# A change to a kernel

A Trainium2 kernel in raw Bass. Each change is traced through the code before it is run; then its result is given, and at the end why.

## The inputs

From the reference program:

~~~python
kernel_name = 'mk_xattn_ffn_d2_seqx_r4_d69b72'
~~~

The reference program's inputs, by name, type and shape:

~~~text
x: float32 [2, 512, 1024]
ctx_4096: float32 [2, 1024, 1024]
mask_SxS2_bk0: bool [512, 1024]
L0_xattn_w_q: float32 [1024, 1024]
L0_xattn_w_k: float32 [256, 1024]
L0_xattn_w_v: float32 [256, 1024]
L0_xattn_w_out: float32 [1024, 1024]
L0_ffn_W_base: float32 [1024, 1024]
L0_ffn_b_base: float32 [1024]
L0_ffn_enc0: float32 [32, 1024]
L0_ffn_enc1: float32 [8, 1024]
L0_ffn_coefs0: float32 [3, 1024, 32]
L0_ffn_coefs1: float32 [3, 1024, 8]
L0_ffn_mask0: bool [3, 1024, 32]
L0_ffn_mask1: bool [3, 1024, 8]
L1_xattn_x1_scale: float32 [1]
L1_xattn_x1_zp: float32 [1]
L1_xattn_x2_scale: float32 [1]
L1_xattn_x2_zp: float32 [1]
L1_ffn_W_res: float32 [16, 1024]
L1_ffn_W_pre: float32 [4, 1024]
L1_ffn_W_post: float32 [4, 1024]
L1_ffn_H_res_base: float32 [4, 4]
L1_ffn_H_pre_base: float32 [4]
L1_ffn_H_post_base: float32 [4]
L1_ffn_gate: float32 [1]
L1_ffn_W_branch: float32 [256, 256]
~~~

## The kernel

This version passes the check below. Parts that the changes do not touch are left out, as marked.

~~~python
from contextlib import ExitStack
import numpy as np
import concourse.bass as bass
import concourse.mybir as mybir
F32 = mybir.dt.float32
F32R = mybir.dt.float32r
BF16 = mybir.dt.bfloat16
U8 = mybir.dt.uint8
ALU = mybir.AluOpType
ACT = mybir.ActivationFunctionType
AX = mybir.AxisListType
ds = bass.ds
P = 128
B, S, D = 2, 512, 1024
S2 = 1024
TOK = B * S
NT = TOK // P
KT = D // P
HEADS, GROUPS, DH = 32, 8, 32
HPG = HEADS // GROUPS
BG = B * GROUPS
KVT = GROUPS * DH // P
QT = S // P
NK = S2 // P
HALF = 512
# ... lines 26 to 32 left out
STREAMS, CH = 4, 256
# ... lines 34 to 45 left out
class Handover:
    def __init__(self, nc, right, stack):
# ... lines 48 to 54 left out
        self.mk8 = self.XS[:, NT - 1, :].bitcast(U8).rearrange("p (t k) -> p t k", t=QT)
# ... lines 56 to 60 left out
    def store_last(self, sp, KHd, KLd):
        rows, cols = slice((B * KVT - 1) * P, B * KVT * P), slice(HALF, S2)
        sp.dma_start(KHd[rows, cols], self.oh[:, 1, :].bitcast(F32)).then_inc(self.stored[1], 16)
        sp.dma_start(KLd[rows, cols], self.ol[:, 1, :].bitcast(F32)).then_inc(self.stored[1], 16)
# ... lines 65 to 74 left out
def stage_a(nc, ident, hand, x, ctx_in, ctxT, mask, w_q, w_k, w_v, quant, QHd, QLd, KHd, KLd, Vd, Q2d):
    with ExitStack() as stack:
# ... lines 77 to 169 left out
        def _(sp):
# ... lines 171 to 194 left out
            def store(m):
                sp.wait_ge(mm_free, m + 1 + 4)
                src, r = weights(m // 2)
                if src is w_q:
                    row = slice(r * P + m % 2 * (GROUPS * P), r * P + m % 2 * (GROUPS * P) + P)
                    hi_dst, lo_dst = (d.rearrange("a r q -> (a r) q")[row, :] for d in (QHd, QLd))
                else:
                    b = int(m >= M_K1)
                    rows = slice(b * GROUPS * DH + r * P, b * GROUPS * DH + (r + 1) * P)
                    cols = slice(m % 2 * HALF, (m % 2 + 1) * HALF)
                    hi_dst, lo_dst = KHd[rows, cols], KLd[rows, cols]
                sp.dma_start(hi_dst, oh[:, m % 2, :].bitcast(F32)).then_inc(stored[m % 2], 16)
                sp.dma_start(lo_dst, ol[:, m % 2, :].bitcast(F32)).then_inc(stored[m % 2], 16)
# ... lines 208 to 225 left out
            for m in range(2):
                store(m)
            load_w(4)
            for m in range(2, 4):
                store(m)
# ... lines 231 to 239 left out
            for t in range(KT):
# ... lines 241 to 244 left out
                store(M_Q + 2 * t)
                store_q2(t)
                store(M_Q + 2 * t + 1)
# ... lines 248 to 256 left out
            for c in range(KT, 2 * KT):
# ... lines 258 to 260 left out
                if m == M_LAST + 1:
                    store(M_LAST)
                store_q2(c)
                if m < M_V1:
                    store(m)
# ... lines 266 to 574 left out
class LastUnit:
# ... lines 576 to 588 left out
    def weigh(self, pe, kts):
        UQ = 2 * P
        pe.wait_ge(self.kept[kts[0] // (NK // 2)], BG * QT * HPG)
# ... lines 592 to 597 left out
    def spread(self, pe, ident):
        pe.wait_ge(self.rec_ready, 2 * BG)
        pe.wait_ge(self.O_kept, BG)
        for qt in range(QT):
# ... lines 602 to 609 left out
    def spread_out(self, pool, u):
        n = QT * HPG
# ... lines 612 to 621 left out
    def store(self, sp, AOd):
        sp.wait_ge(self.AO_ready, BG)
        sp.dma_start(AOd[BG - 1], self.AOs[:, 1, :]).then_inc(self.stored[1], 16)
    def wait_stores(self, engine):
        engine.wait_ge(self.stored[0], 16 * (BG // 2))
        engine.wait_ge(self.stored[1], 16 * (BG // 2) + 16)
def stage_b(nc, ident, hand, QHd, QLd, KHd, KLd, Vd, AOd, early, start_early_loads, end):
    with ExitStack() as stack:
# ... lines 630 to 633 left out
        STEPS = QT * HPG
# ... lines 635 to 645 left out
        mbias = sb("b_mbias", [P, QT, S2], BF16)
        Qs, Ks, Vs, mk8 = hand.Qs, hand.Ks, hand.Vs, hand.mk8
        wide = hand.oh[:, 0, :].bitcast(F32).rearrange("p (t n) -> p t n", t=QT)
# ... lines 649 to 671 left out
        def _(sp):
            def store(bg, u):
                sp.wait_ge(AO_ready, bg + 1)
                sp.dma_start(AOd[ds(bg, 1)].rearrange("a p q -> p (a q)"), AOs[:, u, :]).then_inc(stored[u], 16)
# ... lines 676 to 681 left out
            with sp.Fori(0, BG // 2 - 1) as it:
                for u in range(2):
# ... lines 684 to 687 left out
                    store(it * 2 + u, u)
# ... lines 689 to 692 left out
            store(BG - 2, 0)
        @block.tensor
        def _(pe):
# ... lines 696 to 717 left out
            def spread_rec(it, u):
                pe.wait_ge(rec_ready, it * 4 + 2 * u)
                pe.wait_ge(O_kept, it * 2 + u)
                for qt in range(QT):
# ... lines 722 to 757 left out
        def _(act):
            def exponentials(it, k, first=False):
                if first and k == 1:
                    act.wait_ge(hand.v_stored, 16 * B)
                if first and k == PR - 1:
                    act.wait_ge(gp_ready, QT - 1)
# ... lines 764 to 852 left out
        def _(pool):
# ... lines 854 to 856 left out
            for qt in range(1, QT):
# ... lines 858 to 862 left out
            pool.wait_ge(gp_ready, QT)
# ... lines 864 to 870 left out
class EarlyLoads:
    def __init__(self, nc, stack, XR):
        self.XR = XR
        self.src = stack.enter_context(nc.sbuf_tensor("c_src", [P, 2, D], F32))
        self.wst = stack.enter_context(nc.sbuf_tensor("c_wst", [P, 2, D], F32))
# ... lines 876 to 878 left out
    def start(self, sp, w_out, W_base):
        for h in range(2):
            ks = slice(h * (KT // 2), (h + 1) * (KT // 2))
            sp.dma_start(self.XR[:, ks, :], w_out[h * (D // 2):(h + 1) * (D // 2), :].rearrange(
# ... lines 883 to 885 left out
    def load_attention(self, sp, AOd, t):
        b, qt = divmod(t, QT)
# ... lines 888 to 890 left out
class QuantLoads:
# ... lines 892 to 897 left out
    def start(self, sp, quant, Q2d):
        for i in range(4):
            sp.dma_start(self.par[:, i:i + 1], quant[i].partition_broadcast(P)).then_inc(self.par_in, 16)
        for b in range(B):
            rows = Q2d[b * S2:(b + 1) * S2, :].rearrange("(k p) n -> p k n", p=P)
            sp.dma_start(self.q2[:, b * NK:(b + 1) * NK, :], rows).then_inc(self.q2_in[b], 16)
class TailLoads:
    NL = STREAMS * STREAMS + 2 * STREAMS
    def __init__(self, nc, stack, at):
# ... lines 907 to 910 left out
        self.wb = sb("e_wb", [P, CH // P, CH], 4 * KB)
# ... lines 912 to 926 left out
class Streams:
    def __init__(self, nc, stack):
# ... lines 929 to 934 left out
        self.XN = nc.alloc_sbuf_tensor_at("XN", [P, NT, D], F32, offset=nc.sbuf_base)
def stage_cd(nc, ident, XR, streams, right, early, late, tail_in, x, W_base, b_base, AOd, quant, Q2d, enc0, enc1, coefs0, coefs1, mask0,
            mask1, fourier, end, sems):
    with ExitStack() as stack:
# ... lines 939 to 944 left out
        rstd, nmr, meansq, rowterm, LG, XN = (streams.rstd, streams.nmr, streams.meansq, streams.rowterm, streams.LG,
                                              streams.XN)
# ... lines 947 to 972 left out
        LG_GROUPS = ((0, QT), (QT, NT - 2), (NT - 2, NT))
# ... lines 974 to 1080 left out
        def slot(t):
            return slice(t % QT * P, (t % QT + 1) * P)
# ... lines 1083 to 1087 left out
        def _(sp):
# ... lines 1089 to 1097 left out
            end.store(sp, AOd)
# ... lines 1099 to 1101 left out
            sp.dma_start(XR[:, 0, :], x[0:P, :]).then_inc(x_in[0], 16)
            sp.dma_start(XR[:, 1:NT, :], x[P:TOK, :].rearrange("(t p) n -> p t n", p=P)).then_inc(x_in[1], 16)
# ... lines 1104 to 1119 left out
            for i in range(1, NT):
                if i - 1 in END:
                    load_base(END[i - 1])
                if i + 3 == QT:
# ... lines 1124 to 1135 left out
        def _(pe):
            def turn(dst_slot, rows, done):
                for k in range(KT):
                    last = pe.transpose(psT[:, dst_slot, k, :], rows[:, k * P:(k + 1) * P], ident[:])
# ... lines 1140 to 1224 left out
            def product_q(t):
# ... lines 1226 to 1230 left out
                for n in range(2):
                    cols = slice(n * HALF, (n + 1) * HALF)
                    for k in range(KT):
                        mm = pe.matmul(psM[:, t % 2, cols], q1T[:, t % 2, k, :], q2[:, t // QT * NK + k, cols],
# ... lines 1235 to 1245 left out
            def turn_x(t):
# ... lines 1247 to 1251 left out
                for k in range(KT):
                    last = pe.transpose(psX(t)[:, k, :], XR[:, t, k * P:(k + 1) * P], ident[:])
                last.then_inc(x_turned, 1)
            def logits(g):
# ... lines 1256 to 1264 left out
                first = a % QT * P
# ... lines 1266 to 1293 left out
            for t in range(NT):
# ... lines 1295 to 1299 left out
                if t == QT + 1:
# ... lines 1301 to 1311 left out
        def _(act):
# ... lines 1313 to 1317 left out
            def norm(t, u, turned_count):
# ... lines 1319 to 1321 left out
                act.activation(src[:, u, :].rearrange("p (a n) -> p a n", a=1), XR[:, ds(t, 1), :], ACT.Identity,
# ... lines 1323 to 1336 left out
            for k in range(KT):
                act.wait_ge(wo_in[k // (KT // 2)], 16)
                act.activation(WOh[:, k, :], XR[:, k, :], ACT.Copy).then_inc(wo_hi, 1)
# ... lines 1340 to 1379 left out
            def scale_y(t):
# ... lines 1381 to 1383 left out
                act.activation(y[:, t % 2, :], XR[:, t, :], ACT.Relu, bias=qbias[:, t:t + 1], scale=qscale[:, t:t + 1]
# ... lines 1385 to 1401 left out
            def keep_x(t):
                act.wait_ge(x_turned, t + 1)
                if t == QT:
                    act.wait_ge(logits_mm, 1)
                rows = slice(0, KT // 2 if t == NT - 1 else KT)
                act.copy(xT[:, rows, slot(t)], psX(t)[:, rows, :]).then_inc(x_kept, 1)
# ... lines 1408 to 1425 left out
            for t in range(NT):
                if 1 < t + 1 < NT:
                    keep_q(t + 1)
                if t == QT + 2:
# ... lines 1430 to 1444 left out
        def _(dve):
# ... lines 1446 to 1467 left out
            def residual(t, u, tiles_before):
                row = XR[:, ds(t, 1), :].rearrange("p a n -> p (a n)")
# ... lines 1470 to 1492 left out
            def add_update(t):
                rows = wst[:, t % 2, :].rearrange("p (k n) -> p k n", k=KT)
                dve.wait_ge(lowrank, t + 1)
                dve.wait_ge(w_in[t % 2], 16 * (t // 2 + 1))
                dve.tensor_tensor(rows, psT[:, 0, :, :], rows, ALU.add).then_inc(w_added, 1)
# ... lines 1498 to 1504 left out
            for k in range(KT):
                lo_part(WOl[:, k, :], XR[:, k, :], WOh[:, k, :], wo_hi, k + 2, wo_split)
# ... lines 1507 to 1568 left out
            def combine(t):
                row = XR[:, t, :]
# ... lines 1571 to 1645 left out
        def _(pool):
# ... lines 1647 to 1652 left out
            with pool.Fori(0, NT) as t:
                row = XR[:, ds(t, 1), :].rearrange("p a n -> p (a n)")
                pool.wait_ge(normed, t + 1)
                pool.tensor_tensor(row, row, wst[:, 0, :], ALU.add).then_inc(biased, 1)
            for t in range(NT):
                pool.wait_ge(scaled, t + 1)
                pool.wait_ge(col_ready, t // QT + 1)
# ... lines 1660 to 1663 left out
                pool.tensor_tensor(XR[:, t, :], XR[:, t, :], colterm[:, t // QT, :], ALU.add).then_inc(corrected, 1)
# ... lines 1665 to 1669 left out
def stage_e(nc, ident, XR, streams, tail, out):
    with ExitStack() as stack:
        def sb(name, shape, dt=F32):
            return stack.enter_context(nc.sbuf_tensor(name, shape, dt))
        def sem(name):
            return stack.enter_context(nc.semaphore(name))
        NL = tail.NL
        NR = STREAMS * STREAMS
        ROUNDS = (7, 21, 21)
        NEAR = 4
        assert 1 + sum(ROUNDS) == SINK_ITERS
        CHAINS = 2
        CHT = CH // P
        wb, base, gt, par_in = tail.wb, tail.base, tail.gt, tail.par_in
        LG, XN, rowterm, rstd, nmr = streams.LG, streams.XN, streams.rowterm, streams.rstd, streams.nmr
        sb("e_below", [P, NT, D])
        TG = P // STREAMS
        QB = 7
        NQ = 2 * NT
        gi = sb("e_gi", [P, STREAMS, STREAMS])
        lift = sb("e_lift", [P, 2])
        soft2 = sb("e_soft2", [P, NT, 2, 2])
        mx = sb("e_mx", [P, NT, 2])
        hp = sb("e_hp", [P, NT, 2 * STREAMS])
        sums = sb("e_sums", [P, 2 * NT + 1])
        hinv = sb("e_hinv", [P, 2 * NT + 1])
        hs = sums[:, 0:2 * NT].rearrange("p (t g n) -> p t g n", g=2, n=1)
        gp = hinv[:, 2 * NT:2 * NT + 1]
        Z = sb("e_Z", [P, NT, STREAMS, STREAMS])
        zx = sb("e_zx", [P, NT, STREAMS])
        zc = sb("e_zc", [P, NT, STREAMS])
        E0 = sb("e_E0", [P, NT, STREAMS, STREAMS])
        M = sb("e_M", [P, NT, STREAMS, STREAMS])
        MT = sb("e_MT", [P, NT, STREAMS, STREAMS])
        T = sb("e_T", [P, NT, STREAMS, STREAMS])
        ra = sb("e_ra", [P, NT, STREAMS])
        cb = sb("e_cb", [P, NT, STREAMS])
        H = sb("e_H", [P, NT, NR])
        xpT = sb("e_xpT", [P, 2, CHT, P])
        yp = sb("e_yp", [P, 2, D])
        dp = sb("e_dp", [P, 2, STREAMS, P])
        XNg = sb("e_XNg", [P, NT, STREAMS, CH])
        block_ident = sb("e_block_ident", [P, TG])
        row_g = sb("e_row_g", [P, STREAMS, NT])
        Hd = sb("e_Hd", [P, NT, STREAMS, STREAMS, TG])
        psT = stack.enter_context(nc.psum_tensor("e_psT", [P, 2, KT, P], F32))
        psP2 = stack.enter_context(nc.psum_tensor("e_psP", [P, 2, HALF], F32))
        psY2 = stack.enter_context(nc.psum_tensor("e_psY", [P, 2, HALF], F32))
        psP = [psP2[:, u, 0:CH].rearrange("p (k n) -> p k n", k=CHT) for u in range(2)]
        psY = psY2[:, 0, 0:CH]
        psT_flat = psT[:].rearrange("p u k n -> p (u k n)")
        psZ = [psT_flat[:, q * HALF:(q + 1) * HALF] for q in range(4)] + [psP2[:, u, :] for u in range(2)] + [psY2[:, 0, :]]
        psH = psY2[:, 1, 0:STREAMS * NT * STREAMS].rearrange("p (g t i) -> p g t i", g=STREAMS, t=NT)
        psR = psY2[:, 1, HALF - STREAMS * NT:HALF].rearrange("p (g t) -> p g t", g=STREAMS)
        assert len(psZ) == QB
        setup = sem("e_setup")
        gate_step = sem("e_gate_step")
        lg = sem("e_lg")
        exps = sem("e_exps")
        soft_step = sem("e_soft_step")
        chain = sem("e_chain")
        sink = sem("e_sink")
        pre_spread = sem("e_pre_spread")
        pre_mm = sem("e_pre_mm")
        pre_kept = sem("e_pre_kept")
        branch = sem("e_branch")
        post_scaled = sem("e_post_scaled")
        post_mm = sem("e_post_mm")
        post_added = sem("e_post_added")
        spread = sem("e_spread")
        streams_in = sem("e_streams_in")
        mixed_pe = sem("e_mixed_pe")
        rows_added = sem("e_rows_added")
        rows_kept = sem("e_rows_kept")
        out_done = sem("e_out_done")
        block = stack.enter_context(nc.Block())
        def group(g):
            return slice(g * TG, (g + 1) * TG)
        def stream(n):
            return slice(n * CH, (n + 1) * CH)
# ... lines 1750 to 1755 stand in the diff
            else:
                engine.wait_ge(rows_added, q + 1 - QB)
        def psD(u):
# ... lines 1759 to 1784 stand in the diff
            def pre_stream(t):
                pe.wait_ge(pre_spread, t + 1)
                if t >= 2:
                    pe.wait_ge(pre_kept, t - 1)
                for k in range(CHT):
                    for n in range(STREAMS):
                        last = pe.matmul(psP[t % 2][:, k, :], XN[:, t, n * CH + k * P:n * CH + (k + 1) * P],
                                         dp[:, t % 2, n, :], start=(n == 0), stop=(n == STREAMS - 1))
                last.then_inc(pre_mm, 1)
            def branch_product(t):
                pe.wait_ge(pre_kept, t + 1)
                if t:
                    pe.wait_ge(post_scaled, t)
                for k in range(CHT):
                    last = pe.matmul(psY, xpT[:, t % 2, k, :], wb[:, k, :], start=(k == 0), stop=(k == CHT - 1))
                last.then_inc(branch, 1)
            def post_sum(t):
                if t >= 2:
                    pe.wait_ge(post_added, t - 1)
                def part(g, rows, first):
                    for i in range(STREAMS):
                        last = pe.matmul(psD(t % 2)[group(i), g * CH:(g + 1) * CH], ident[:, group(g)], rows[:, stream(i)],
                                         start=first, stop=not first)
                    return last
                for g in range(0, STREAMS, 2):
                    part(g, XR[:, t, :], True)
                pe.wait_ge(post_scaled, t + 1)
                for g in range(0, STREAMS, 2):
                    part(g, yp[:, t % 2, :], False)
                    part(g + 1, XR[:, t, :], True)
                    last = part(g + 1, yp[:, t % 2, :], False)
                last.then_inc(post_mm, 1)
            for g in range(STREAMS):
                for i in range(STREAMS):
                    last = pe.matmul(psR[group(i), g, :], ident[:, group(g)], rowterm[:], start=True, stop=True)
            last.then_inc(spread, 1)
            pre_stream(0)
            for t in range(NT):
                branch_product(t)
                if t + 1 < NT:
                    pre_stream(t + 1)
                post_sum(t)
            pe.wait_ge(post_added, NT)
# ... lines 1828 to 1834 stand in the diff
                for n in range(STREAMS):
                    last = pe.matmul(psH[group(n), g, :, :], ident[:, group(g)], by_stream[:, n, :, :], start=True, stop=True)
            last.then_inc(spread, 1)
            for q in range(NQ):
                t, u = divmod(q, 2)
                if u == 0:
                    pe.wait_ge(sink, t + 3)
                if q >= QB:
                    wait_half(pe, q - QB)
                for g in (2 * u, 2 * u + 1):
                    last = pe.matmul(psZ[q % QB][:, g % 2 * CH:(g % 2 + 1) * CH],
                                     Hd[:, t, g, :, :].rearrange("p i r -> p (i r)"), XNg[:, t, g, :],
                                     start=(q >= QB), stop=(q >= QB or g % 2 == 1))
                last.then_inc(mixed_pe, 1)
        @block.scalar
        def _(act):
            act.wait_ge(setup, 2)
            act.wait_ge(lg, 2)
            act.activation(E0[:], Z[:], ACT.Exp, bias=lift[:, 1:2]).then_inc(exps, 1)
            act.wait_ge(lg, 4)
            act.activation(MT[:], T[:].rearrange("p t i j -> p t j i"), ACT.Exp, bias=lift[:, 0:1]).then_inc(exps, 1)
            act.activation(M[:], T[:], ACT.Exp, bias=lift[:, 0:1]).then_inc(exps, 1)
            act.wait_ge(soft_step, 1)
            act.activation(hp[:], LG[:, :, NR:NL], ACT.Exp).then_inc(exps, 1)
            def pre_diagonals(t):
                act.activation(XN[:, t, :], XR[:, t, :], ACT.Identity, bias=nmr[:, t:t + 1], scale=rstd[:, t:t + 1])
                if t >= 2:
                    act.wait_ge(pre_mm, t - 1)
                for n in range(STREAMS):
                    last = act.activation(dp[:, t % 2, n, :], ident[:], ACT.Copy, scale=hp[:, t, n:n + 1])
                last.then_inc(pre_spread, 1)
            def keep_pre(t):
                act.wait_ge(pre_mm, t + 1)
                if t >= 2:
                    act.wait_ge(branch, t - 1)
                act.copy(xpT[:, t % 2, :, :], psP[t % 2]).then_inc(pre_kept, 1)
            def post_scale(t):
                act.wait_ge(branch, t + 1)
                if t >= 2:
                    act.wait_ge(post_mm, t - 1)
                for n in range(STREAMS):
                    last = act.activation(yp[:, t % 2, n * CH:(n + 1) * CH], psY, ACT.Copy,
                                          scale=hp[:, t, STREAMS + n:STREAMS + n + 1])
                last.then_inc(post_scaled, 1)
            def keep_sum(t):
                act.wait_ge(post_mm, t + 1)
                for g in range(STREAMS):
                    cols = slice(g * CH, (g + 1) * CH)
                    last = act.activation(XR[:, t, cols], psD(t % 2)[:, cols], ACT.Identity, bias=row_g[:, g, t:t + 1])
                last.then_inc(post_added, 1)
            act.wait_ge(spread, 1)
            act.copy(row_g[:], psR).then_inc(exps, 1)
            act.wait_ge(exps, 5)
            act.wait_ge(soft_step, 4)
            pre_diagonals(0)
            keep_pre(0)
            pre_diagonals(1)
            for t in range(NT):
                post_scale(t)
                if t + 1 < NT:
                    keep_pre(t + 1)
                if t + 2 < NT:
                    pre_diagonals(t + 2)
                keep_sum(t)
# ... lines 1899 to 1904 stand in the diff
            def over(a, n):
                return a.unsqueeze(a.ndim).to_broadcast(list(a.shape) + [n])
            dve.wait_ge(par_in, 80)
            Zl = LG[:, :, 0:NR].rearrange("p t (i j) -> p t i j", i=STREAMS)
            dve.tensor_reduce(zx[:], Zl, AX.X, ALU.max).then_inc(lg, 1)
            dve.wait_ge(lg, 1)
            dve.tensor_tensor(Z[:], Zl, over(zx[:], STREAMS), ALU.subtract).then_inc(lg, 1)
            dve.wait_ge(lg, 2)
            by_col = "p t i j -> p t j i"
            dve.tensor_reduce(zc[:], Z[:].rearrange(by_col), AX.X, ALU.max).then_inc(lg, 1)
            dve.wait_ge(lg, 3)
            dve.tensor_tensor(T[:], Z[:], zc[:].unsqueeze(2).to_broadcast([P, NT, STREAMS, STREAMS]), ALU.subtract
                              ).then_inc(lg, 1)
            dve.wait_ge(exps, 1)
            dve.tensor_reduce(zx[:], E0[:], AX.X, ALU.add).then_inc(lg, 1)
            dve.wait_ge(lg, 5)
            dve.reciprocal(ra[:], zx[:]).then_inc(lg, 1)
            dve.tensor_reduce(mx[:], LG[:, :, NR:NL].rearrange("p t (g n) -> p t g n", g=2), AX.X, ALU.max
                              ).then_inc(lg, 1)
            dve.tensor_reduce(block_ident[:], ident[:].rearrange("p (n r) -> p r n", n=STREAMS), AX.X, ALU.add
                              ).then_inc(lg, 1)
            dve.wait_ge(lg, 6)
            dve.wait_ge(exps, 3)
            cuts = [NT * c // CHAINS for c in range(CHAINS + 1)]
            groups = [(c, slice(cuts[c], cuts[c + 1])) for c in range(CHAINS)]
            def times(n, axis, factor, out, src):
                for c, g in groups:
                    f = factor[:, g, :].unsqueeze(axis).to_broadcast([P, g.stop - g.start, STREAMS, STREAMS])
                    dve.wait_ge(chain, n + c)
                    dve.tensor_tensor(out[:, g], src[:, g], f, ALU.mult).then_inc(chain, 1)
            def inverse_sum(n, out):
                for c, g in groups:
                    dve.wait_ge(chain, n + c)
                    dve.tensor_reduce(zx[:, g, :], T[:, g], AX.X, ALU.add).then_inc(chain, 1)
                for c, g in groups:
                    dve.wait_ge(chain, n + (CHAINS + c))
                    dve.reciprocal(out[:, g, :], zx[:, g, :]).then_inc(chain, 1)
            def row_step(n):
                times(n, 2, cb, T, M)
                inverse_sum(n + CHAINS, ra)
            def col_step(n):
                times(n, 2, ra, T, MT)
                inverse_sum(n + CHAINS, cb)
            STEP = 3 * CHAINS
            col_step(1)
            def iterations(rounds, n, near=None):
                for i in range(rounds):
                    if near is not None and i == rounds - NEAR:
                        dve.sem_inc(near, 1)
                    row_step(n + i * 2 * STEP)
                    col_step(n + i * 2 * STEP + STEP)
                return n + rounds * 2 * STEP
            n = STEP + 1
            n = iterations(ROUNDS[0], n)
            dve.wait_ge(soft_step, 3)
            dve.wait_ge(gate_step, 1)
            dve.reciprocal(hinv[:], sums[:]).then_inc(lg, 1)
            n = iterations(ROUNDS[1], n)
            times(n, 3, ra, M, M)
            for c, g in groups:
                dve.wait_ge(chain, n + CHAINS + c)
                dve.tensor_scalar(cb[:, g, :], cb[:, g, :], float(np.exp(LIFT)), None, ALU.mult).then_inc(chain, 1)
            times(n + 2 * CHAINS, 2, cb, M, M)
            for c, g in groups:
                dve.wait_ge(chain, n + 3 * CHAINS + c)
                dve.tensor_copy(MT[:, g], M[:, g].rearrange(by_col)).then_inc(chain, 1)
            for c, g in groups:
                dve.wait_ge(chain, n + 4 * CHAINS + c)
                dve.memset(cb[:, g, :], float(np.exp(-LIFT / 2))).then_inc(chain, 1)
            n += 5 * CHAINS
            n = iterations(ROUNDS[2], n, sink)
            times(n, 3, ra, T, M)
            times(n + CHAINS, 2, cb, T, T)
            dve.wait_ge(chain, n + (3 * CHAINS - 1))
            dve.wait_ge(gate_step, 3)
            Hv = H[:]
            Tf = T[:].rearrange("p t i j -> p t (i j)")
            dve.scalar_tensor_tensor(out=Hv, in0=Tf, scalar=gp,
                                     in1=gi[:].rearrange("p i j -> p (i j)").unsqueeze(1).to_broadcast([P, NT, NR]),
                                     op0=ALU.mult, op1=ALU.add).then_inc(sink, 1)
            dve.wait_ge(spread, 2)
            dve.wait_ge(lg, 9)
            for t in range(NT):
                dve.tensor_tensor(Hd[:, t], psH[:, :, t, :].unsqueeze(3).to_broadcast([P, STREAMS, STREAMS, TG]),
                                  block_ident[:].unsqueeze(1).unsqueeze(1).to_broadcast([P, STREAMS, STREAMS, TG]),
# ... lines 1990 to 2035 left out
def program(nc, x, ctx_in, ctxT, mask, w_q, w_k, w_v, w_out, W_base, b_base, enc0, enc1, coefs0, coefs1, mask0, mask1,
# ... lines 2037 to 2045 left out
    with nc.sbuf_tensor("ident", [P, P], F32) as ident, ExitStack() as right, ExitStack() as sems:
        hand = Handover(nc, right, sems)
        stage_a(nc, ident, hand, x, ctx_in, ctxT, mask, w_q, w_k, w_v, quant, QHd, QLd, KHd, KLd, Vd, Q2d)
        with nc.sbuf_tensor("XR", [P, NT, D], F32) as XR, ExitStack() as kept:
            streams = Streams(nc, kept)
            with ExitStack() as stack:
                early = EarlyLoads(nc, stack, XR)
# ... lines 2053 to 2056 left out
                tail = stage_cd(nc, ident, XR, streams, right, early, late,
                                (W_res, W_pre, W_post, H_res_base, H_pre_base, H_post_base, gate, W_branch), x, W_base,
                                b_base, AOd, quant, Q2d, enc0, enc1, coefs0, coefs1, mask0, mask1, fourier, end, sems)
            stage_e(nc, ident, XR, streams, tail, out)
# ... lines 2061 to 2088 left out
~~~

## The check

Each version is built for the chip and then run in the instruction-level simulator with its race detector on. The run must end, and the outputs must be finite and agree with the reference within bounds. A version can fail by a data race, a semaphore race, a deadlock, NaN or inf, wrong values, a read of memory that it has not written, or a refusal by the build. The simulator fills memory that was never written with NaN and refuses most reads of bytes that still belong to an earlier tile.

## Change 1, to the kernel above

~~~diff
--- before.py
+++ after.py
@@ -1750,6 +1750,10 @@
         def kept_half(q):
             t, u = divmod(q, 2)
             return XR[:, t, u * HALF:(u + 1) * HALF]
+        def store(engine, t, tiles, i):
+            rows = out[t * P:(t + tiles) * P, stream(i)].rearrange("(g r) c -> r g c", r=TG)
+            engine.dma_start(rows, XR[group(i), t:t + tiles, :].rearrange("r t (g c) -> r (t g) c", c=CH)
+                             ).then_inc(out_done, 16)
         def wait_half(engine, q):
             if q < QB:
                 engine.wait_ge(rows_kept, q + 1)
@@ -1759,26 +1763,24 @@
             return psT[:, u, :, :].rearrange("p k n -> p (k n)")
         @block.sync
         def _(sp):
-            for t in range(0, NT, 2):
-                sp.wait_ge(pre_spread, t + 2)
+            for t in range(0, NT, QT):
+                sp.wait_ge(pre_spread, t + QT)
                 for n in range(STREAMS):
                     for g in range(STREAMS):
-                        sp.dma_start(XNg[group(n), t:t + 2, g, :], XN[group(g), t:t + 2, stream(n)]
+                        sp.dma_start(XNg[group(n), t:t + QT, g, :], XN[group(g), t:t + QT, stream(n)]
                                      ).then_inc(streams_in, 16)
-            def store(t, g0, gn):
-                rows = out[t * P + g0 * TG:t * P + (g0 + gn) * TG, :]
-                for i in range(STREAMS):
-                    sp.dma_start(rows[:, stream(i)].rearrange("(g r) c -> r g c", g=gn),
-                                 XR[group(i), t, g0 * CH:(g0 + gn) * CH].rearrange("r (g c) -> r g c", g=gn)
-                                 ).then_inc(out_done, 16)
-            for t in range(NT - 1):
-                wait_half(sp, 2 * t)
-                wait_half(sp, 2 * t + 1)
-                store(t, 0, STREAMS)
-            for u in range(2):
-                wait_half(sp, 2 * (NT - 1) + u)
-                store(NT - 1, 2 * u, 2)
-            sp.wait_ge(out_done, 16 * STREAMS * (NT + 1))
+            for t in range(0, NT, 2):
+                both = t < QT
+                if not both:
+                    wait_half(sp, 2 * t + 1)
+                    for i in range(2):
+                        store(sp, t, 1, i)
+                if both:
+                    wait_half(sp, 2 * t + 2)
+                wait_half(sp, 2 * t + 3)
+                for i in range(STREAMS if both else 2):
+                    store(sp, t if both else t + 1, 1 + both, i)
+            sp.wait_ge(out_done, 16 * (2 * STREAMS + STREAMS * QT))
         @block.tensor
         def _(pe):
             pe.wait_ge(par_in, 80)
@@ -1828,7 +1830,7 @@
             pe.wait_ge(sink, 1)
             for q in range(QB):
                 pe.matmul(psZ[q], ident[:], kept_half(q), start=True, stop=False)
-            pe.wait_ge(streams_in, 16 * STREAMS * STREAMS * (NT // 2))
+            pe.wait_ge(streams_in, 16 * STREAMS * STREAMS * (NT // QT))
             pe.wait_ge(sink, 2)
             by_stream = H[:].rearrange("p t (i n) -> p n t i", n=STREAMS)
             for g in range(STREAMS):
@@ -1899,6 +1901,10 @@
             for q in range(QB):
                 act.wait_ge(mixed_pe, q + 1)
                 act.copy(kept_half(q), psZ[q]).then_inc(rows_kept, 1)
+            for t in range(QT, NT):
+                wait_half(act, 2 * t + 1)
+                for i in range(2, STREAMS):
+                    store(act, t, 1, i)
         @block.vector
         def _(dve):
             dve.sem_inc(chain, CHAINS)
~~~

### Trace

1. The hunks in order, with NT=8, QT=4, STREAMS=4, TG=32, CH=256, HALF=512, QB=7, NQ=16.
 - Hunk 1 adds `store(engine, t, tiles, i)`: one DMA from `XR[group(i), t:t+tiles, :]` to `out`, adding 16 to `out_done`.
 - Hunk 2a: the `XNg` loads step by QT instead of 2, waiting on `pre_spread` and incrementing `streams_in`.
 - Hunk 2b: the SP stores take two tiles at a time for t<4. For tiles 4 to 7 SP stores streams 0 and 1 only. The final `out_done` constant changes.
 - Hunk 3: PE's `streams_in` total uses `NT // QT`.
 - Hunk 4: ACT waits with `wait_half` and stores streams 2 and 3 of tiles 4 to 7.

2. Does the new pattern in `store` pair the same elements as the removed one? The old pairing was XR partition 32i+r, tile t, column g*256+c to row t*128+g*32+r, column i*256+c.
 - The new destination is `"(g r) c -> r g c", r=TG`. With tiles=2 it has 256 rows, so g' runs 0..7 and the shape is [32, 8, 256], row t*128+g'*32+r.
 - The source `"r t (g c) -> r (t g) c"` gives g'=4*tile+g. Tile step is 1024 elements and g step is 256 with count 4, so 4*256=1024 and the two merge into a single step of 256 with count 8.
 - For g'=5: source tile t+1, columns 256..511; destination rows (t+1)*128+32 onward. The old mapping says the same.
 - With tiles=1 the shapes are [32, 4, 256] on both sides. The last index, t=7, reaches row 1024=TOK and is in bounds.

3. Is the SBUF side legal for a DMA? Partitions come from dim 0 (`group(i)`, 32 partitions), and later dims stay within the row of NT*D elements. Both sides are F32, so no cast arises, and the destination names each element once. Last-dim runs are 1 KiB; 32*8=256 runs in all is far below 65,535 per engine. ACT may issue a plain DMA: the Trainium skill's DMA page lists ACT beside SP as an HWDGE issuer.

4. `XNg` loads, first trip: t=0 waits `pre_spread` >= 4, then issues 16 DMAs `XNg[group(n), 0:4, g, :]` from `XN[group(g), 0:4, stream(n)]`. Both are [32, 4, 256], with tile step 1024 on each side. The last trip, t=4, waits for 8 and moves tiles 4:8.
 - `pre_diagonals(t)` writes `XN[:, t, :]` and then increments once on its last `dp` activation. ACT is strict FIFO, and ACT issues calls t=0,1,2,... in order, so value 4 follows the `XN` writes of tiles 0..3 and value 8 those of 4..7.
 - Nothing printed in stage E rewrites `XN` afterwards. `pre_stream` on PE only reads it.

5. Can this later wait block anything? `pre_diagonals(7)` is called at t=5 of ACT's loop, and depends on `pre_mm`, `branch` and `post_mm` from PE. PE waits for `streams_in` only after `pe.wait_ge(post_added, NT)`, so no cycle goes through SP.

6. `streams_in` count: 2 trips * 16 DMAs * 16 = 512. PE waits for 16*4*4*(8//4)=512. It is the complete total, so partial completions of different DMAs cannot satisfy it. `XNg` is thus fully landed before the `psZ` products read it. Loads cover n, g in 0..3 and all eight tiles, the same bytes as before.

7. SP stores by hand. `wait_half(q)` is `rows_kept >= q+1` for q<7, else `rows_added >= q-6`.
 - t=0, both: `wait_half(2)` gives `rows_kept` >= 3, `wait_half(3)` gives >= 4. Tiles 0 and 1 hold halves 0..3. Halves 0 and 1 no longer have their own waits; are they covered? ACT runs `for q in range(QB)` with `act.copy(kept_half(q), ...)` each incrementing `rows_kept`, in FIFO order, so 4 means halves 0..3 are complete.
 - t=2, both: `wait_half(6)` gives `rows_kept` >= 7, `wait_half(7)` gives `rows_added` >= 1. Tiles 2 and 3 hold halves 4..7: three from ACT, one from the adder. The semaphore boundary lies between 6 and 7, which is why `2*t+2` is needed here, and it is present.
 - t=4, not both: `wait_half(9)` is `rows_added` >= 3, covering halves 7, 8 and 9; tile 4 is 8 and 9. Then `wait_half(11)` is >= 5 for tile 5, through `store(sp, t + 1, 1 + both, i)` with `both` False, so tiles=1.
 - t=6: `wait_half(13)` is >= 7 for tile 6, `wait_half(15)` is >= 9 for tile 7.

8. Are the skipped `rows_added` values 2, 4, 6 and 8 safe? The code that increments this semaphore is in lines left out. The printed protocol maps value q+1-QB to half q for PE as well, and PE reuses bank q%QB on it: q=14 waits for half 7. One increment per half in q order is what that mapping means; under it, value 3 includes half 8. The writer itself is not visible.

9. ACT's added stores: t=4..7 wait for `rows_added` >= 3, 5, 7, 9, then issue i=2 and i=3. All halves of these tiles are >= 8, so `rows_kept` is not involved. Could ACT's own earlier `keep_sum` writes of XR matter? They precede `post_added`, on which PE waits before making the mixed products, so the later half results come after them.
 - Does anyone wait for ACT after these instructions? The `act.copy` loop with its seven `rows_kept` increments is before them, so PE's `wait_half(pe, 0..6)` is met. `rows_added` reaches 9 from q=7..15 without any store finishing. No cycle is found.

10. Coverage and completion. Tiles 0..3: SP issues i=0..3 in two pairs, 8 DMAs. Tiles 4..7: SP issues i=0,1, 8 DMAs; ACT issues i=2,3, 8 DMAs. Every (tile, stream) is written once, with no overlap in `out`. Total is 24*16=384. The wait is 16*(2*4+4*4)=384. Two queues share `out_done`, and their completions are not mutually ordered, but the only printed wait needs every increment. A late ACT store is therefore waited for by SP before the end.

11. Does anything overwrite XR during the stores? Besides `keep_sum`, whose writes step 9 places before the mixed products, the writers are `kept_half(q)` once for q<7 and the left-out adder for q>=7. PE reads `kept_half(q)` into `psZ[q]` for q<7, and ACT's overwrite waits on `mixed_pe`. A paired store starts only after both its tiles are final, so no later writer of those bytes is seen.

12. Names: `group` and `stream` are defined above `store`; `wait_half` and `store` are both in stage_e's scope, and the old inner `store` is gone. No allocation changes, so no space sum is needed.

13. Weighing: counts, mapping and waits all close. The riskiest new access is the paired store of tiles 2 and 3, whose halves come under two semaphores; `wait_half(sp, 2 * t + 2)` followed by `wait_half(sp, 2 * t + 3)` closes it. What remains is the unseen writer of `rows_added`. The forecast is that the version passes.

Verdict before the run: it passes the check (chance of passing: 92 in 100).

### Result

The version passed the check. It also gave the right result on a Trainium2 chip.

## Why change 1 passed

A near version failed with a data race:

~~~text
RaceCondition: Single-core race (core 0)
READ(XR) without proper synchronization with prior op WRITE(XR) which is Activation instruction #823, but this READ is only synchronized with Activation instructions through #822. The current op is SDMA packets on HWDGE queue of SP (qSPDynamicHW) engines 0,1,2,3,4,5,6,7,8,9,10,11,12,13,14,15 (#377 on engine 0).
Prior Instruction I-8138 : ACT TensorCopy wait:S[e_mixed_pe]>=5 out=[dt.float32@XR_set+2048:[[8192, 128], [1, 512]]] in=[dt.float32@e_psP_set:[[1024, 128], [1, 512]]]  update:S[e_rows_kept]++1
[cut]
~~~

From that version to this one:

~~~diff
--- before.py
+++ after.py
@@ -1776,4 +1776,6 @@
                     for i in range(2):
                         store(sp, t, 1, i)
+                if both:
+                    wait_half(sp, 2 * t + 2)
                 wait_half(sp, 2 * t + 3)
                 for i in range(STREAMS if both else 2):
~~~

The pair of tiles 2 and 3 is where it could most easily break. `store(sp, 2, 2, i)` reads halves 4 to 7. ACT's `act.copy(kept_half(q), psZ[q])` writes halves 4, 5 and 6 under `rows_kept`, while half 7 is counted by `rows_added`. `wait_half(sp, 2 * t + 2)` asks for `rows_kept` >= 7 and `wait_half(sp, 2 * t + 3)` for `rows_added` >= 1. ACT's FIFO order makes the first wait cover halves 4 and 5 too.

The near version lacks the first wait. At t=0 `rows_kept` >= 4 still covers halves 0 to 3, but at t=2 only `rows_added` >= 1 is left. PE's product for half 7 waits for half 0 alone, so that value says nothing of ACT's copies 4 to 6. The message fits: the unsynchronized write #823 waits `e_mixed_pe` >= 5, reads `e_psP_set` and writes at 2048. That is q=4, with `psZ[4]` in `psP2` and 2*1024 elements into the row. Ordering through #822 is the copy of half 3. The reader is an SP DMA, by these figures the tile 2 and 3 store. The rule comes from `wait_half` in the code, and the message confirms it.

The trace in hindsight. The forecast was right. Step 7 decided it: it placed the change of semaphore between halves 6 and 7 and named `wait_half(sp, 2 * t + 2)` as needed, which is the line that the near version lacks. The recounts hold: 512 for `streams_in`, 384 for `out_done`, and `rows_added` thresholds 3, 5, 7 and 9. Step 8, and the part of step 11 on the adder, rested on left-out lines that increment `rows_added`; the pass agrees with one ordered increment per half. The pass and the correct chip result also settle the merged `(t g)` pattern of step 2 and ACT's added stores of step 9.

To carry over. When stores are merged over several tiles and the last part's wait replaces the earlier ones, check whether all parts are counted by the same semaphore; where the count passes to another engine's semaphore inside a merged group, the last wait of each semaphore is needed, unless the value waited for on the later one already covers the first engine's copies through the waits behind it.
